# A change to a kernel

A Trainium2 kernel in raw Bass. Each change is traced through the code before it is run; then its result is given, and at the end why.

## The inputs

The reference program's inputs, by name, type and shape:

~~~text
L0_attn_x: float32 [1, 4096, 256]
L0_attn_ln_w: float32 [256]
L0_attn_ln_b: float32 [256]
L0_attn_W_in: float32 [256, 768]
L0_attn_conv_w: float32 [384, 3]
L0_attn_A: float32 [16, 16]
L0_attn_Bm: float32 [16, 384]
L0_attn_Cm: float32 [384, 16]
L0_attn_W_out: float32 [384, 256]
L0_ffn_sim_matrix: float32 [256, 16]
L0_ffn_gates: float32 [16]
L0_ffn_q_proj: float32 [16, 256, 128]
L0_ffn_k_proj: float32 [16, 256, 128]
L0_ffn_v_proj: float32 [16, 256, 128]
L0_ffn_o_proj: float32 [16, 128, 256]
L0_c: float32 [1, 256]
L0_wmod: float32 [256, 1536]
~~~

## The kernel

This version passes the check below. Parts that the changes do not touch are left out, as marked.

~~~python
from contextlib import ExitStack
import concourse.bass as bass
from concourse import mybir
F32 = mybir.dt.float32
F32R = mybir.dt.float32r
ALU = mybir.AluOpType
ACT = mybir.ActivationFunctionType
AX_X = mybir.AxisListType.X
def adaln_block_kernel(nc, x, ln_w, ln_b, w_in, conv_w, a_mat, a_mat_t, bm_t, cm_t, w_out,
                       sim, gates, q_proj, k_proj, v_proj, o_proj, cond, wmod, out):
    P = 128
    N, C = x.shape
# ... lines 13 to 15 left out
    S = a_mat.shape[0]
    TAPS = conv_w.shape[1]
    E, _, H = q_proj.shape
    BT = 512
    TT = BT // P
    NB = N // BT
    NT = N // P
    KG = N // BT
# ... lines 24 to 27 left out
    GT = BT * S // P
# ... lines 29 to 31 left out
    qk_dram = nc.dram_tensor("qk_scratch", (P, 2, N), F32).ap()
# ... lines 33 to 37 left out
    def upto(i, p, per, k=0):
        return i * (2 * per) + (p * per + k)
    def wait(eng, sem, value):
        if not isinstance(value, int) or value > 0:
            eng.wait_ge(sem, value)
    class Link:
# ... lines 44 to 48 left out
        def done(self, ins):
            ins.then_inc(self.sem, 1)
            self.n += 1
        def wait(self):
            self.eng.wait_ge(self.sem, self.base + self.n)
# ... lines 54 to 61 left out
    def following(i, p):
        return (i, 1) if p == 0 else (i + 1, 0)
    nc.disable_value_cache = True
    with ExitStack() as whole:
# ... lines 66 to 69 left out
        def sem(name):
            return whole.enter_context(nc.semaphore(name))
        sb = alloc(whole)
        ident = sb("ident", [P, P])
        ones_f = sb("ones_f", [P, P])
        ones_r = sb("ones_r", [1, P], F32R)
        modv = sb("modv", [P, 6, C])
        w_all = sb("w_all", [P, NT, E])
        inv_sum = sb("inv_sum", [P, TT, 1])
        mx = sb("mx", [P, TT, KG])
        ps = whole.enter_context(nc.psum_tensor("ps", [P, 8, 512], F32))
# ... lines 81 to 95 left out
        k_t = carve([N])
        v_all = carve([NT, H])
# ... lines 98 to 126 left out
        k_hi = memory_r[:, 0:N]
        q_hi = memory_r[:, N:N + 2 * BT].rearrange("p (q n) -> p q n", q=2)
# ... lines 129 to 167 left out
        acc = w_stage[:, 0:2 * H3].rearrange("p (a n) -> p a n", a=2)
        qk_st = w_stage[:, 2 * H3:2 * H3 + 4 * P].rearrange("p (a b n) -> p a b n", a=2, b=2)
# ... lines 170 to 222 left out
        u_ready = sem("u_ready")
        r_ready = sem("r_ready")
        bu_mm = sem("bu_mm")
# ... lines 226 to 236 left out
        x2_out = sem("x2_out")
# ... lines 238 to 249 left out
        xlo_ready = sem("xlo_ready")
# ... lines 251 to 254 left out
        w_ready = sem("w_ready")
        moe_mm = sem("moe_mm")
        moe_acc = sem("moe_acc")
        qk_mm = sem("qk_mm")
        qk_ready = sem("qk_ready")
        qk_out = [sem("qk_out0"), sem("qk_out1")]
        v_out = [sem("v_out0"), sem("v_out1")]
        kv_in = [sem(f"kv_in{g}") for g in range(NB)]
        q_in = sem("q_in")
        q_hi_ready = sem("q_hi_ready")
        k_hi_ready = sem("k_hi_ready")
        max_mm = sem("max_mm")
        max_red = sem("max_red")
# ... lines 268 to 270 left out
        MOE_BANKS, QK_BANK = 4, 7
        X0, X1, X2 = 4, 5, 6
        DVE_A, DVE_B, POOL_A, POOL_B = 4, 23, 2, 2
# ... lines 274 to 284 left out
        def tiles(i, p, t=0, n=1):
            return bass.ds(i * (2 * TT) + p * TT + t, n)
# ... lines 287 to 290 left out
        with nc.Block() as block:
            @block.sync
            def _(sp):
# ... lines 294 to 309 left out
                for dst, src in params:
                    sp.dma_start(dst, src).then_inc(params_in, 16)
# ... lines 312 to 339 left out
                def x2_store(i, p):
                    sp.wait_ge(x2_ready, upto(i, p, 1, 1))
                    sp.dma_start(tok_view(x2_dram)[:, tiles(i, p, 0, TT), :], x2).then_inc(x2_out, 16)
                def x_load(i, p):
                    sp.wait_ge(r_ready, upto(i, p, 1, 0))
                    sp.dma_start(xt, xv[:, tiles(i, p, 0, TT), :]).then_inc(x_in, 16)
# ... lines 346 to 355 left out
                def slot(i, p, ahead):
                    if ahead >= 2:
                        x_load(i + 1, p)
                    if ahead >= 1:
                        states_round(*following(i, p))
                        x2_store(*following(i, p))
# ... lines 362 to 368 stand in the diff
                                sp.wait_ge(xlo_ready, NB)
                                sp.wait_ge(w_ready, NB)
                                sp.wait_ge(moe_mm, (NB - 1) * STEPS)
                                sp.wait_ge(u_ready, NB)
                                sp.wait_ge(bu_mm, NB)
                            for n in range(2):
                                sp.wait_ge(qk_out[n], 16 * (g + 1) * TT // 2)
                                sp.wait_ge(v_out[n], 16 * (g + 1) * TT // 2)
                            sp.dma_start(k_t[:, g * BT:(g + 1) * BT], qk_dram[:, 1, g * BT:(g + 1) * BT]
                                         ).then_inc(kv_in[g], 16)
                            sp.dma_start(v_all[:, g * TT:(g + 1) * TT, :],
                                         v_dram.rearrange("(n p) h -> p n h", p=P)[:, g * TT:(g + 1) * TT, :]
                                         ).then_inc(kv_in[g], 16)
                            if g == 0:
                                sp.dma_start(q_st[:, 0], qk_dram[:, 0, 0:BT]).then_inc(q_in, 16)
                            if g == NB // 2:
                                sp.wait_ge(q_hi_ready, 1)
                                sp.dma_start(q_st[:, 1], qk_dram[:, 0, BT:2 * BT]).then_inc(q_in, 16)
                slots(sp, slot)
            @block.gpsimd
            def _(pool):
# ... lines 390 to 394 left out
                nc.gpsimd.memset(ones_f[:], 1.0).then_inc(pool_const, 1)
# ... lines 396 to 423 left out
                def residual(i, p):
                    pool.wait_ge(n2_ready, upto(i, p, 1, 1))
                    ga = modv[:, 2:3, :].to_broadcast([P, TT, C])
                    nc.gpsimd.tensor_tensor(hb, hb, ga, ALU.mult).then_inc(h_scaled, 1)
                    wait(pool, x2_out, upto(i, p, 16, 0))
                    wait(pool, h2_ready, upto(i, p, 1, 0))
                    pool.wait_ge(h_scaled, upto(i, p, 1, 1))
                    nc.gpsimd.tensor_tensor(x2, xt, hb, ALU.add).then_inc(r_ready, 1)
                def conv_out(i, p):
                    pool.wait_ge(csig_ready, upto(i, p, 1, 1))
                    nc.gpsimd.tensor_tensor(sg, sg, cv, ALU.mult).then_inc(u_ready, 1)
                def row_norms(i, p):
                    pool.wait_ge(sumsq_ready, upto(i, p, 1, 1))
                    wait(pool, w_ready, upto(i, p, 1, 0))
# ... lines 438 to 443 left out
                    nc.gpsimd.tensor_tensor(xt_lo[p], h2t, xt_hi[p].bitcast(F32), ALU.subtract
                                            ).then_inc(xlo_ready, 1)
# ... lines 446 to 464 left out
            def _(act):
# ... lines 466 to 471 left out
                nc.scalar.copy(win_hi, win).then_inc(win_hi_ready, 1)
                nc.scalar.copy(cm_parts[:], cm_ld).then_inc(cm_hi_ready, 1)
                act.wait_ge(mod_mm, 1)
                nc.scalar.copy(modv[:, 3], ps[:, X1, C:2 * C])
                nc.scalar.copy(modv[:, 2], ps[:, X1, 0:C]).then_inc(mod_copied, 1)
                def split_w(e0, e1):
                    for e in range(e0, e1):
                        act.wait_ge(w_in_sem[e % W_BUFS], 16 * 3 * (e // W_BUFS + 1))
                        nc.scalar.copy(w_hi[:, :, e], w_staged[e % W_BUFS]).then_inc(w_hi_ready, 1)
# ... lines 481 to 489 left out
                def project_out(i, p, first=False):
                    wait(act, conv_ready, upto(i, p, 1, 0))
                    wait(act, u_ready, upto(i, p, 1, 0))
# ... lines 493 to 496 left out
                    else:
                        nc.scalar.copy(data[:, :, 0:TAPS - 1], data[:, :, BT:BT + TAPS - 1]).then_inc(halo_ready, 1)
                        act.wait_ge(halo_ready, upto(i, p, 1, 0))
                    for f in range(2 * FI):
                        act.wait_ge(proj_mm, upto(i, p, 2 * FI, f + 1))
                        src = ps[:, X0 + (f + 2) % 3, :]
                        if f < FI:
                            nc.scalar.copy(data[:, f, TAPS - 1:], src)
                            nc.scalar.mul(cv[:, f], src, cw[:, f, TAPS - 1:TAPS]).then_inc(proj_evac, 1)
                        else:
                            if f == FI:
                                wait(act, out_mm, upto(i, p, 1, 0))
                            nc.scalar.activation(gy[:, f - FI], src, ACT.Sigmoid).then_inc(proj_evac, 1)
                def conv_sigmoid(i, p):
                    act.wait_ge(conv_ready, upto(i, p, 1, 1))
                    wait(act, bu_mm, upto(i, p, 1, 0))
                    act.wait_ge(ht_lo_ready, upto(i, p, 1, 1))
                    nc.scalar.activation(sg, cv, ACT.Sigmoid).then_inc(csig_ready, 1)
                def bu_store(i, p):
                    act.wait_ge(bu_mm, upto(i, p, 1, 1))
                    wait(act, bu_out, upto(i, p, 16, 0))
                    nc.scalar.copy(bu[:], ps[0:S, X1, :]).then_inc(bu_ready, 1)
# ... lines 519 to 529 left out
                def x_parts(i, p):
                    act.wait_ge(h2_transposed, upto(i, p, 1, 1))
                    act.wait_ge(sumsq_ready, upto(i, p, 1, 1))
                    src = ps[:, X1:X1 + 2, :]
# ... lines 534 to 537 left out
                    nc.scalar.copy(xt_hi[p], src).then_inc(h2t_ready, 1)
                def exp(i, p):
                    act.wait_ge(shifted_ready, upto(i, p, 1, 1))
                    nc.scalar.activation(shifted[:], shifted[:], ACT.Exp).then_inc(exp_ready, 1)
                def evacuate(i, p, t):
                    act.wait_ge(qk_mm, upto(i, p, TT, t + 1))
                    wait(act, qk_out[t % 2], upto(i, p, 16 * TT // 2, 16 * (t // 2)))
                    nc.scalar.copy(qk_st[:, t % 2], ps[:, QK_BANK, 0:2 * P].rearrange("p (a n) -> p a n", a=2)
                                   ).then_inc(qk_ready, 1)
                    act.wait_ge(qk_ready, upto(i, p, TT, t + 1))
# ... lines 548 to 553 stand in the diff
                conv_sigmoid(0, 0)
                split_w(3, 6)
                bu_store(0, 0)
                split_w(6, 9)
                def pieces(ahead, c, a, tile):
                    if ahead >= 2:
                        hidden(*a)
                    tile(0)
                    if ahead >= 2:
# ... lines 563 to 578 left out
                def slot(i, p, ahead):
                    if ahead:
                        pieces(ahead, following(i, p), (i + 1, p), lambda t: evacuate(i, p, t))
                    else:
                        act.wait_ge(q_in, 16)
                        act.wait_ge(moe_mm, (NB - 1) * STEPS)
                        nc.scalar.copy(q_hi[:, 0], q_st[:, 0]).then_inc(q_hi_ready, 1)
                        for t in range(TT):
                            for g in (2 * t, 2 * t + 1):
                                if g < NB - 1:
# ... lines 589 to 598 stand in the diff
                link, more = Link(dve, dve_a, DVE_A), Link(dve, dve_b, DVE_B)
                taps = Link(dve, conv_link, TAPS - 2)
                tt, tr, ts = nc.vector.tensor_tensor, nc.vector.tensor_reduce, nc.vector.tensor_scalar
                def split_w(e0, e1):
                    for e in range(e0, e1):
                        dve.wait_ge(w_hi_ready, e + 1)
                        tt(w_lo[:, :, e], w_staged[e % W_BUFS], w_hi[:, :, e].bitcast(F32), ALU.subtract
                           ).then_inc(w_lo_ready, 1)
                def stats(src, n, chain):
# ... lines 608 to 610 left out
                    chain.wait()
# ... lines 612 to 629 left out
                def norm_piece(n, i, p):
# ... lines 631 to 645 left out
                    else:
                        wait(dve, bu_mm, upto(i, p, 1, 0))
# ... lines 648 to 681 left out
                def gate_times_y(i, p):
                    dve.wait_ge(y_mm, upto(i, p, 1, 1))
                    dve.wait_ge(proj_evac, upto(i, p, 2 * FI, 2 * FI))
                    tt(gy, gy, ps[:, X0:X0 + FI, :], ALU.mult).then_inc(gy_ready, 1)
# ... lines 686 to 688 left out
                def x2_piece(n, i, p):
                    if n == 0:
# ... lines 691 to 693 left out
                        tt(x2, x2, out_ps, ALU.add).then_inc(x2_ready, 1)
# ... lines 695 to 699 left out
                    elif n == 2:
                        more.wait()
# ... lines 702 to 710 left out
                    else:
                        more.wait()
# ... lines 713 to 716 left out
                def route_piece(n, i, p):
# ... lines 718 to 778 left out
                    else:
                        link.wait()
                        nc.vector.tensor_copy(w_all[:, tiles(i, p, 0, TT), :], w_cur[:, p]).then_inc(w_ready, 1)
# ... lines 782 to 795 left out
                def max_piece(n):
                    g, t = divmod(n, TT)
                    dve.wait_ge(max_mm, n + 1)
                    tr(mx[:, t, g:g + 1], ps[:, X0 + n % 2, :], AX_X, ALU.max).then_inc(max_red, 1)
                def pow_copy(k):
                    dve.wait_ge(pow_mm, k)
                    nc.vector.tensor_copy(powers[:, k, pad:], ps[:, QK_BANK, 0:P])
                    nc.vector.tensor_copy(powers_t[:, k % 2], ps[:, QK_BANK, P:2 * P]).then_inc(pow_ready, 1)
# ... lines 804 to 826 left out
                ts(col_inv[:], ps[:, QK_BANK, 0:E], 1e-24, None, ALU.max).then_inc(col_ss, 1)
# ... lines 828 to 832 left out
                tt(win_lo, win, win_hi.bitcast(F32), ALU.subtract).then_inc(win_free, 1)
# ... lines 834 to 837 left out
                tt(xt_lo[1], ht, xt_hi[1].bitcast(F32), ALU.subtract).then_inc(ht_lo_ready, 1)
# ... lines 839 to 859 left out
                tt(sg, sg, cv, ALU.mult).then_inc(u_ready, 1)
# ... lines 861 to 865 left out
                tt(wout[:], wout[:], modv[:, 2:3, :].to_broadcast([P, FI, C]), ALU.mult).then_inc(wout_ready, 1)
# ... lines 867 to 888 left out
                def slot(i, p, ahead):
                    c, a = following(i, p), (i + 1, p)
                    dve.wait_ge(w_ready, upto(i, p, 1, 1))
                    for s in range(STEPS):
                        t, e = divmod(s, E)
                        dve.wait_ge(moe_mm, upto(i, p, STEPS, s + 1))
# ... lines 895 to 901 stand in the diff
                            nc.vector.scalar_tensor_tensor(out=dst, in0=src, scalar=w, in1=dst,
                                                           op0=ALU.mult, op1=ALU.add).then_inc(moe_acc, 1)
                        if ahead:
                            if s in DVE_PIECES:
                                kind, n = DVE_PIECES[s]
                                piece(n, kind, c, a, ahead)
# ... lines 908 to 917 left out
            def _(pe):
# ... lines 919 to 930 left out
                def next_power(k):
# ... lines 932 to 934 left out
                    nc.tensor.matmul(ps[:, QK_BANK, P:2 * P], m, mt, start=True, stop=True).then_inc(pow_mm, 1)
# ... lines 936 to 942 left out
                def project(f, i, p):
                    if f == 0:
                        pe.wait_ge(ht_lo_ready, upto(i, p, 1, 1))
                        wait(pe, x2_ready, upto(i, p, 1, 0))
                    wait(pe, proj_evac, upto(i, p, 2 * FI, f - 2))
                    cols = slice(f * P, (f + 1) * P)
                    for k in range(KC):
                        for n, (a, b) in enumerate(((win_hi, xt_hi), (win_hi, xt_lo), (win_lo, xt_hi))):
                            ins = nc.tensor.matmul(ps[:, X0 + (f + 2) % 3, :], a[:, k, cols], b[1 - p][:, k, :],
                                                   start=(k == 0 and n == 0), stop=(k == KC - 1 and n == 2))
                    ins.then_inc(proj_mm, 1)
                def input_term(i, p):
                    pe.wait_ge(u_ready, upto(i, p, 1, 1))
# ... lines 956 to 960 left out
                    ins.then_inc(bu_mm, 1)
                def carry_piece(i, p):
                    pe.wait_ge(w_ready, upto(i, p, 1, 0))
# ... lines 964 to 966 left out
                def scan_piece(k, i, p, first=False):
# ... lines 968 to 974 left out
                    src, dst = scan_s[k % 2], ps[:, X0, (k % 2) * GT:(k % 2 + 1) * GT]
# ... lines 976 to 1019 left out
                def max_piece(n):
                    g, t = divmod(n, TT)
                    if n == 0:
                        pe.wait_ge(q_hi_ready, 1)
                    pe.wait_ge(k_hi_ready, g + 1)
                    if n >= 2:
                        pe.wait_ge(max_red, n - 1)
                    nc.tensor.matmul(ps[:, X0 + n % 2, :], q_hi[:, 0, t * P:(t + 1) * P], k_hi[:, g * BT:(g + 1) * BT],
                                     start=True, stop=True).then_inc(max_mm, 1)
# ... lines 1029 to 1057 left out
                def slot(i, p, ahead):
                    c, a = following(i, p), (i + 1, p)
                    pe.wait_ge(xlo_ready, upto(i, p, 1, 1))
# ... lines 1061 to 1106 left out
        PB = 3
        pf = sb("pf", [P, PB, BT])
        p_hi = sb("p_hi", [P, PB, BT], F32R)
        p_lo = sb("p_lo", [P, PB, BT], F32R)
        p_sum = carve([2, BT], at=2 * N + 2 * BT)
        ot_hi = sb("ot_hi", [P, 2, BT], F32R)
        ot_lo = sb("ot_lo", [P, 2, BT], F32R)
        neg_max = sb("neg_max", [P, TT])
        neg_row = sb("neg_row", [1, 2, BT], F32R)
        w_out_s = sb("w_out_s", [P, 2, TT, E])
        y = carve([2, C], at=2 * N + 4 * BT)
        yo = carve([2, C], at=2 * N + 4 * BT + 2 * C)
        x2b = sb("x2b", [P, TT, C])
# ... lines 1120 to 1130 left out
        pf_ready = sem("pf_ready")
        p_hi_ready = sem("p_hi_ready")
        p_lo_ready = sem("p_lo_ready")
        p_summed = sem("p_summed")
        pv_mm = sem("pv_mm")
        sum_mm = sem("sum_mm")
        inv_sum_ready = sem("inv_sum_ready")
        w_out_ready = sem("w_out_ready")
        ot_hi_ready = sem("ot_hi_ready")
        ot_lo_ready = sem("ot_lo_ready")
        o_mm = sem("o_mm")
        y_acc = sem("y_acc")
# ... lines 1143 to 1154 stand in the diff
            start()
            body(0, 0, True, False)
            body(0, 1, False, False)
            with eng.Fori(1, NB // 2 - 1) as i:
                body(i, 0, False, False)
                body(i, 1, False, False)
            body(NB // 2 - 1, 0, False, False)
            body(NB // 2 - 1, 1, False, True)
            finish()
        with nc.Block() as block:
            @block.sync
            def _(sp):
# ... lines 1167 to 1169 left out
                def outputs(i, p):
                    wait(sp, yo_ready, upto(i, p, TT, 0))
                    sp.dma_start(x2b[:], tok_view(x2_dram)[:, tiles(i, p, 0, TT), :]).then_inc(x2_in, 16)
                    for t in range(TT):
                        sp.wait_ge(yo_ready, upto(i, p, TT, t + 1))
                        sp.dma_start(ov[:, tiles(i, p, t), :], yo[:, t % 2:t % 2 + 1, :]).then_inc(out_done[t % 2], 16)
# ... lines 1176 to 1180 left out
                for n in range(2):
                    sp.wait_ge(out_done[n], 16 * NB * TT // 2)
            @block.gpsimd
            def _(pool):
                def finish_tile(i, p, t):
                    pool.wait_ge(y_acc, upto(i, p, TT * E, (t + 1) * E))
                    wait(pool, out_done[t % 2], upto(i, p, 16 * TT // 2, 16 * (t // 2)))
                    nc.gpsimd.tensor_tensor(yo[:, t % 2], y[:, t % 2], modv[:, 5], ALU.mult).then_inc(yo_scaled, 1)
                    if t == 0:
                        pool.wait_ge(x2_in, upto(i, p, 16, 16))
                    pool.wait_ge(yo_scaled, upto(i, p, TT, t + 1))
                    nc.gpsimd.tensor_tensor(yo[:, t % 2], yo[:, t % 2], x2b[:, t], ALU.add).then_inc(yo_ready, 1)
                def body(i, p, first, last):
                    for j in range(NT):
                        pool.wait_ge(pf_ready, upto(i, p, NT, j + 1))
                        if j == 0:
                            wait(pool, sum_mm, upto(i, p, 1, -1))
                            apart(pool)
                            nc.gpsimd.tensor_copy(p_sum[:, p], pf[:, 0]).then_inc(p_summed, 1)
                        else:
                            pool.wait_ge(p_summed, upto(i, p, NT, j))
                            nc.gpsimd.tensor_tensor(p_sum[:, p], p_sum[:, p], pf[:, j % PB], ALU.add
                                                    ).then_inc(p_summed, 1)
                        if not first and j % PAIRS == LAG + 1 and j >= PAIRS:
                            finish_tile(*before(i, p), j // PAIRS - 1)
# ... lines 1206 to 1213 stand in the diff
                def load_q(i, p):
                    act.wait_ge(q_lo_ready, upto(i, p, 1, -1))
                    act.dma_start(q_st[:, p], qk_dram[:, 0, bass.ds(i * (2 * BT) + p * BT, BT)]).then_inc(q_in, 16)
                def split_q(i, p):
# ... lines 1218 to 1236 stand in the diff
                        if more and j == PB:
                            load_q(i + 1, p)
                        if first and j % 2 == 1 and j // 2 < NB - 2:
                            split_v(j // 2 + 2)
                        if first and j == O_FROM:
                            act.wait_ge(o_in, 16)
# ... lines 1243 to 1248 stand in the diff
                        wait(act, pv_mm, upto(i, p, NT, j - PB + 1))
                        buf = j % PB
                        nc.scalar.activation(pf[:, buf], ps[:, S_BANK + j % 2, :], ACT.Exp, scale=SCALE
# ... lines 1252 to 1265 stand in the diff
                    dve.wait_ge(q_hi_ready, upto(i, p, 1, 1))
                    nc.vector.tensor_tensor(q_lo[:, p], q_st[:, p], q_hi[:, p].bitcast(F32), ALU.subtract
                                            ).then_inc(q_lo_ready, 1)
                def low_k(g):
                    dve.wait_ge(k_hi_ready, g + 1)
                    keys = slice(g * BT, (g + 1) * BT)
                    nc.vector.tensor_tensor(k_lo[:, keys], k_t[:, keys], k_hi[:, keys].bitcast(F32), ALU.subtract
                                            ).then_inc(k_lo_ready, 1)
                def low_v(g):
                    dve.wait_ge(v_hi_ready, g + 1)
                    keys = slice(g * TT, (g + 1) * TT)
                    nc.vector.tensor_tensor(v_lo[:, keys], v_all[:, keys], v_hi[:, keys].bitcast(F32), ALU.subtract
                                            ).then_inc(v_lo_ready, 1)
                def low_o(n):
                    dve.wait_ge(o_hi_ready, n + 1)
                    pair = slice(2 * n, 2 * n + 2)
                    nc.vector.tensor_tensor(o_lo[:, pair], o_stage[:, pair], o_hi[:, pair].bitcast(F32), ALU.subtract
                                            ).then_inc(o_lo_ready, 1)
# ... lines 1284 to 1290 stand in the diff
                    wait(dve, neg_mm, upto(i, p, 1, 0))
                    nc.vector.tensor_reduce(neg_max[:], mx[:], AX_X, ALU.max, negate=True).then_inc(neg_max_ready, 1)
                def start():
                    split_q(0, 0)
                    low_k(0)
                    for t in range(TT):
                        dve.wait_ge(max_mm, NT - TT + t + 1)
# ... lines 1298 to 1304 stand in the diff
                    wait(dve, pv_mm, upto(i, p, NT, j - PB + 1))
                    nc.vector.tensor_tensor(p_lo[:, j % PB], pf[:, j % PB], p_hi[:, j % PB].bitcast(F32),
                                            ALU.subtract).then_inc(p_lo_ready, 1)
                def accumulate(i, p, j):
                    t, pair = divmod(j, PAIRS)
                    dve.wait_ge(o_mm, upto(i, p, NT, j + 1))
                    for n in range(2):
                        e = 2 * pair + n
                        src, w = ps[:, Y_BANK + j % 2, n * C:(n + 1) * C], w_out_s[:, p, t, e:e + 1]
                        if e == 0:
                            wait(dve, yo_ready, upto(i, p, TT, t - 1))
                            nc.vector.tensor_scalar(y[:, t % 2], src, w, None, ALU.mult).then_inc(y_acc, 1)
                        else:
# ... lines 1318 to 1323 stand in the diff
                            (low_v if j % 2 else low_k)(j // 2 + 1)
                        if first and O_FROM < j <= O_FROM + E // 2:
                            low_o(j - O_FROM - 1)
# ... lines 1327 to 1351 stand in the diff
                def max_piece(i, p, j):
# ... lines 1353 to 1361 stand in the diff
                    wait(pe, neg_row_ready, upto(i, p, 1, 0))
                    for t in range(TT):
                        ins = nc.tensor.transpose(ps[0:1, NEG_BANK, t * P:(t + 1) * P], neg_max[:, t:t + 1], ident[:])
                    ins.then_inc(neg_mm, 1)
                def scores(i, p, j):
                    if j == 0:
                        pe.wait_ge(q_lo_ready, upto(i, p, 1, 1))
                        pe.wait_ge(neg_row_ready, upto(i, p, 1, 1))
                    wait(pe, p_hi_ready, upto(i, p, NT, j - 1))
                    keys, dst = slice(j * P, (j + 1) * P), ps[:, S_BANK + j % 2, :]
                    nc.tensor.matmul(dst, k_hi[:, keys], q_hi[:, p], start=True, stop=False)
                    nc.tensor.matmul(dst, k_hi[:, keys], q_lo[:, p], start=False, stop=False)
                    nc.tensor.matmul(dst, k_lo[:, keys], q_hi[:, p], start=False, stop=False)
                    nc.tensor.matmul(dst, ones_r[:], neg_row[:, p], start=False, stop=True).then_inc(s_mm, 1)
                def values(i, p, j):
                    if j == 0:
                        wait(pe, ot_lo_ready, upto(i, p, 1, -1))
                    pe.wait_ge(p_lo_ready, upto(i, p, NT, j + 1))
                    dst, buf = ps[:, O_BANK + p, :], j % PB
# ... lines 1381 to 1392 stand in the diff
                                               b[:, 2 * pair:2 * pair + 2].rearrange("p e c -> p (e c)"),
                                               start=(n == 0), stop=(n == 2))
                    ins.then_inc(o_mm, 1)
                def start():
                    pe.wait_ge(k_hi_ready, NB)
                    for t in range(TT):
                        nc.tensor.matmul(ps[:, MAX_BANK + t, :], q_hi[:, 0, t * P:(t + 1) * P], k_hi[:, N - BT:],
                                         start=True, stop=True).then_inc(max_mm, 1)
                    max_transposes(0, 0)
                def body(i, p, first, last):
                    for j in range(NT + LAG):
                        if first and j % TT == 0 and j < NT:
                            pe.wait_ge(k_lo_ready, j // TT + 1)
                        if first and j % TT == LAG:
                            pe.wait_ge(v_lo_ready, j // TT + 1)
# ... lines 1408 to 1431 stand in the diff
    import concourse.bacc as bacc
    from concourse.bass_utils import run_bass_kernel_spmd
    a = {name[3:]: np.asarray(value) for name, value in inputs.items()}
    n, c = a["attn_x"].shape[1:]
    by_column = lambda v: v.reshape(-1, 128).T
    laid = {
# ... lines 1438 to 1453 left out
~~~

## The check

Each version is built for the chip and then run in the instruction-level simulator with its race detector on. The run must end, and the outputs must be finite and agree with the reference within bounds. A version can fail by a data race, a semaphore race, a deadlock, NaN or inf, wrong values, a read of memory that it has not written, or a refusal by the build. The simulator fills memory that was never written with NaN and refuses most reads of bytes that still belong to an earlier tile.

## Change 1, to the kernel above

~~~diff
--- before.py
+++ after.py
@@ -362,7 +362,7 @@
                     if ahead >= 2:
                         scan_load(i + 1, p)
                     if ahead == 0:
-                        for g in range(NB):
+                        for g in range(NB - 1):
                             if g == 0:
                                 sp.wait_ge(h2t_ready, NB)
                                 sp.wait_ge(x2_out, 16 * NB)
@@ -548,6 +548,18 @@
                     cols = bass.ds(i * (2 * BT) + p * BT + t * P, P)
                     act.dma_start(qk_dram[:, :, cols], qk_st[:, t % 2]).then_inc(qk_out[t % 2], 16)
                     act.dma_start(v_dram[cols, :], acc[:, t % 2, 2 * H:]).then_inc(v_out[t % 2], 16)
+                def last_tile(t):
+                    tile, cols = NT - TT + t, slice(N - BT + t * P, N - BT + (t + 1) * P)
+                    act.wait_ge(qk_mm, tile + 1)
+                    act.wait_ge(qk_out[t % 2], 16 * (tile // 2))
+                    nc.scalar.copy(v_all[:, tile], acc[:, t % 2, 2 * H:])
+                    nc.scalar.copy(k_t[:, cols], ps[:, QK_BANK, P:2 * P])
+                    ins = nc.scalar.copy(k_hi[:, cols], ps[:, QK_BANK, P:2 * P])
+                    if t == TT - 1:
+                        ins.then_inc(k_hi_ready, 1)
+                    nc.scalar.copy(qk_st[:, t % 2, 0], ps[:, QK_BANK, 0:P]).then_inc(qk_ready, 1)
+                    act.wait_ge(qk_ready, tile + 1)
+                    act.dma_start(qk_dram[:, 0, cols], qk_st[:, t % 2, 0]).then_inc(qk_out[t % 2], 16)
                 split_w(0, 3)
                 hidden(0, 0)
                 project_out(0, 0, first=True)
@@ -589,10 +601,13 @@
                                     act.wait_ge(kv_in[g], 32)
                                     nc.scalar.copy(k_hi[:, g * BT:(g + 1) * BT], k_t[:, g * BT:(g + 1) * BT]
                                                    ).then_inc(k_hi_ready, 1)
-                            evacuate(i, p, t)
-                        for n in range(2):
-                            act.wait_ge(qk_out[n], 16 * NB * TT // 2)
-                            act.wait_ge(v_out[n], 16 * NB * TT // 2)
+                            if t == 0:
+                                act.wait_ge(x2_out, 16 * NB)
+                                act.wait_ge(xlo_ready, NB)
+                                act.wait_ge(w_ready, NB)
+                                act.wait_ge(u_ready, NB)
+                                act.wait_ge(bu_mm, NB)
+                            last_tile(t)
                 slots(act, slot)
             @block.vector
             def _(dve):
@@ -895,7 +910,10 @@
                         src, w, dst = ps[:, s % MOE_BANKS, 0:H3], w_cur[:, p, t, e:e + 1], acc[:, t % 2]
                         if e == 0:
                             wait(dve, qk_mm, upto(i, p, TT, t - 1))
-                            wait(dve, v_out[t % 2], upto(i, p, 16 * TT // 2, 16 * (t // 2)))
+                            if ahead or t < 2:
+                                wait(dve, v_out[t % 2], upto(i, p, 16 * TT // 2, 16 * (t // 2)))
+                            else:
+                                dve.wait_ge(qk_ready, NT - TT + t - 1)
                             ts(dst, src, w, None, ALU.mult).then_inc(moe_acc, 1)
                         else:
                             dve.wait_ge(moe_acc, upto(i, p, STEPS, s))
@@ -1143,12 +1161,32 @@
         yo_ready = sem("yo_ready")
         yo_scaled = sem("yo_scaled")
         x2_in = sem("x2_in")
+        tail_scaled = sem("tail_scaled")
+        tail_summed = sem("tail_summed")
+        tail_acc = sem("tail_acc")
+        tail_joined = sem("tail_joined")
         out_done = [sem("out_done0"), sem("out_done1")]
         S_BANK, MAX_BANK, O_BANK, Y_BANK, NEG_BANK = 0, 2, 3, 5, 7
+        MAX_BANKS = (MAX_BANK, NEG_BANK)
+        SUM_BANK = Y_BANK
+        MAX_AT, n = {}, 0
+        for j in range(NT):
+            MAX_AT[j] = [n + m for m in range(2 if j % 5 == 4 else 1) if n + m < NT]
+            n += len(MAX_AT[j])
+        MAX_DONE = max(j for j in range(NT) if MAX_AT[j]) + 1
         O_FROM = 2 * NB
         LAG = 2
         PAIRS = E // 2
         assert TT * PAIRS == NT and TT * KG == NT
+        ACT_PAIRS = (1, 3, 5)
+        act_part = p_sum[:, 0].rearrange("p (a c) -> p a c", a=2)
+        def by_act(j):
+            return j % PAIRS in ACT_PAIRS
+        def n_act(j):
+            return sum(by_act(m) for m in range(j))
+        def n_dve(j):
+            return j - n_act(j)
+        ADDS = 2 * len(ACT_PAIRS) - 1
         def before(i, p):
             return (i - 1, 1) if p == 0 else (i, 0)
         def cycle(eng, start, body, finish):
@@ -1206,8 +1244,23 @@
                     if not first:
                         finish_tile(*before(i, p), TT - 1)
                 def finish():
-                    for t in range(TT):
-                        finish_tile(NB // 2 - 1, 1, t)
+                    done = 0
+                    for j in range(NT):
+                        if not by_act(j):
+                            continue
+                        t, a = j // PAIRS, n_act(j)
+                        halves = [pf[:, a % PB, n * C:(n + 1) * C] for n in range(2)]
+                        total = act_part[:, t % 2]
+                        pool.wait_ge(tail_scaled, a + 1)
+                        if j % PAIRS == ACT_PAIRS[0]:
+                            wait(pool, tail_joined, t - 1)
+                            nc.gpsimd.tensor_tensor(total, halves[0], halves[1], ALU.add).then_inc(tail_summed, 1)
+                            done += 1
+                        else:
+                            for n in range(2):
+                                pool.wait_ge(tail_summed, done)
+                                nc.gpsimd.tensor_tensor(total, total, halves[n], ALU.add).then_inc(tail_summed, 1)
+                                done += 1
                 cycle(pool, lambda: None, body, finish)
             @block.scalar
             def _(act):
@@ -1218,19 +1271,20 @@
                     act.wait_ge(q_in, upto(i, p, 16, 16))
                     nc.scalar.copy(q_hi[:, p], q_st[:, p]).then_inc(q_hi_ready, 1)
                 def split_v(g):
-                    act.wait_ge(kv_in[g], 32)
+                    if g < NB - 1:
+                        act.wait_ge(kv_in[g], 32)
                     nc.scalar.copy(v_hi[:, g * TT:(g + 1) * TT], v_all[:, g * TT:(g + 1) * TT]).then_inc(v_hi_ready, 1)
                 def max_row(i, p):
                     act.wait_ge(neg_mm, upto(i, p, 1, 1))
                     nc.scalar.copy(neg_row[:, p], ps[0:1, NEG_BANK, :]).then_inc(neg_row_ready, 1)
                 def start():
-                    last_keys = slice(N - BT, N)
-                    act.wait_ge(kv_in[NB - 1], 32)
-                    nc.scalar.copy(k_hi[:, last_keys], k_t[:, last_keys]).then_inc(k_hi_ready, 1)
                     split_q(0, 1)
                     split_v(0)
                     split_v(1)
                     max_row(0, 0)
+                    for n in range(2):
+                        act.wait_ge(qk_out[n], 16 * NB * TT // 2)
+                        act.wait_ge(v_out[n], 16 * (NB - 1) * TT // 2)
                 def body(i, p, first, last):
                     more = not last and not (isinstance(i, int) and i == NB // 2 - 1)
                     for j in range(NT):
@@ -1243,6 +1297,8 @@
                         if first and O_FROM <= j < O_FROM + E // 2:
                             pair = slice(2 * (j - O_FROM), 2 * (j - O_FROM) + 2)
                             nc.scalar.copy(o_hi[:, pair], o_stage[:, pair]).then_inc(o_hi_ready, 1)
+                        if not last and j == MAX_DONE + 2:
+                            max_row(*following(i, p))
                         act.wait_ge(s_mm, upto(i, p, NT, j + 1))
                         wait(act, p_summed, upto(i, p, NT, j - PB + 1))
                         wait(act, p_lo_ready, upto(i, p, NT, j - PB + 1))
@@ -1252,14 +1308,29 @@
                                              ).then_inc(pf_ready, 1)
                         nc.scalar.activation(p_hi[:, buf], ps[:, S_BANK + j % 2, :], ACT.Exp, scale=SCALE
                                              ).then_inc(p_hi_ready, 1)
-                    if not last:
-                        max_row(*following(i, p))
+                    if more:
+                        split_q(i + 1, p)
                     act.wait_ge(pv_mm, upto(i, p, NT, NT))
                     wait(act, o_mm, upto(i, p, NT, -NT))
                     nc.scalar.copy(ot_hi[:, p], ps[:, O_BANK + p, :]).then_inc(ot_hi_ready, 1)
-                    if more:
-                        split_q(i + 1, p)
-                cycle(act, start, body, lambda: None)
+                def finish():
+                    act.wait_ge(w_out_ready, NB)
+                    act.wait_ge(p_summed, NB * NT)
+                    act.wait_ge(p_lo_ready, NB * NT)
+                    for j in range(NT):
+                        if not by_act(j):
+                            continue
+                        t, a = j // PAIRS, n_act(j)
+                        act.wait_ge(o_mm, (NB - 1) * NT + j + 1)
+                        if a >= PB:
+                            before_it = a - PB + 1
+                            act.wait_ge(tail_summed, 2 * before_it - (before_it + len(ACT_PAIRS) - 1) // len(ACT_PAIRS))
+                        for n in range(2):
+                            e = 2 * (j % PAIRS) + n
+                            ins = nc.scalar.mul(pf[:, a % PB, n * C:(n + 1) * C],
+                                                ps[:, Y_BANK + j % 2, n * C:(n + 1) * C], w_out_s[:, 1, t, e:e + 1])
+                        ins.then_inc(tail_scaled, 1)
+                cycle(act, start, body, finish)
             @block.vector
             def _(dve):
                 def split_q(i, p):
@@ -1284,7 +1355,7 @@
                 def max_piece(i, p, j):
                     dve.wait_ge(max_mm, upto(i, p, NT, j + 1))
                     t, g = divmod(j, KG)
-                    nc.vector.tensor_reduce(mx[:, t, g:g + 1], ps[:, MAX_BANK, :], AX_X, ALU.max
+                    nc.vector.tensor_reduce(mx[:, t, g:g + 1], ps[:, MAX_BANKS[j % 2], :], AX_X, ALU.max
                                             ).then_inc(max_red, 1)
                 def max_all(i, p):
                     dve.wait_ge(max_red, upto(i, p, NT, NT))
@@ -1298,7 +1369,6 @@
                         nc.vector.tensor_reduce(mx[:, t, KG - 1:KG], ps[:, MAX_BANK + t, :], AX_X, ALU.max
                                                 ).then_inc(max_red, 1)
                     max_all(0, 0)
-                    split_q(0, 1)
                     low_v(0)
                 def low_part(i, p, j):
                     dve.wait_ge(p_hi_ready, upto(i, p, NT, j + 1))
@@ -1318,6 +1388,17 @@
                             dve.wait_ge(y_acc, upto(i, p, TT * E, t * E + e))
                             nc.vector.scalar_tensor_tensor(out=y[:, t % 2], in0=src, scalar=w, in1=y[:, t % 2],
                                                            op0=ALU.mult, op1=ALU.add).then_inc(y_acc, 1)
+                def low_output(i, p):
+                    dve.wait_ge(ot_hi_ready, upto(i, p, 1, 1))
+                    nc.vector.tensor_tensor(ot_lo[:, p], ps[:, O_BANK + p, :], ot_hi[:, p].bitcast(F32),
+                                            ALU.subtract).then_inc(ot_lo_ready, 1)
+                def softmax_sums(i, p):
+                    dve.wait_ge(sum_mm, upto(i, p, 1, 1))
+                    nc.vector.reciprocal(inv_sum[:, :, 0], ps[:, SUM_BANK, 0:TT]).then_inc(inv_sum_ready, 1)
+                    dve.wait_ge(inv_sum_ready, upto(i, p, 1, 1))
+                    nc.vector.tensor_tensor(w_out_s[:, p], w_all[:, tiles(i, p, 0, TT), :],
+                                            inv_sum[:].to_broadcast([P, TT, E]), ALU.mult).then_inc(w_out_ready, 1)
+                    dve.wait_ge(w_out_ready, upto(i, p, 1, 1))
                 def body(i, p, first, last):
                     for j in range(NT + LAG):
                         if first and j // 2 < NB - 1:
@@ -1327,25 +1408,58 @@
                         if 1 <= j <= NT:
                             low_part(i, p, j - 1)
                         if not last and j < NT:
-                            max_piece(*following(i, p), j)
-                        if not first and j >= LAG:
-                            accumulate(*before(i, p), j - LAG)
-                    if not last:
-                        max_all(*following(i, p))
-                    dve.wait_ge(sum_mm, upto(i, p, 1, 1))
-                    nc.vector.reciprocal(inv_sum[:, :, 0], ps[:, MAX_BANK, 0:TT]).then_inc(inv_sum_ready, 1)
-                    dve.wait_ge(inv_sum_ready, upto(i, p, 1, 1))
-                    nc.vector.tensor_tensor(w_out_s[:, p], w_all[:, tiles(i, p, 0, TT), :],
-                                            inv_sum[:].to_broadcast([P, TT, E]), ALU.mult).then_inc(w_out_ready, 1)
-                    dve.wait_ge(ot_hi_ready, upto(i, p, 1, 1))
-                    nc.vector.tensor_tensor(ot_lo[:, p], ps[:, O_BANK + p, :], ot_hi[:, p].bitcast(F32),
-                                            ALU.subtract).then_inc(ot_lo_ready, 1)
-                    dve.wait_ge(w_out_ready, upto(i, p, 1, 1))
-                    if not last and not (isinstance(i, int) and i == NB // 2 - 1):
-                        split_q(i + 1, p)
+                            for n in MAX_AT[j]:
+                                max_piece(*following(i, p), n)
+                            if j == MAX_DONE:
+                                max_all(*following(i, p))
+                            if j == MAX_DONE + 1:
+                                split_q(*following(i, p))
+                        if not first:
+                            if j == 0:
+                                low_output(*before(i, p))
+                            if j == 1:
+                                softmax_sums(*before(i, p))
+                            if j >= LAG:
+                                accumulate(*before(i, p), j - LAG)
                 def finish():
+                    i, p = NB // 2 - 1, 1
+                    low_output(i, p)
+                    softmax_sums(i, p)
+                    chain = 0
+                    def join(t, chain):
+                        dve.wait_ge(tail_summed, (t + 1) * ADDS)
+                        dve.wait_ge(tail_acc, chain)
+                        nc.vector.tensor_tensor(y[:, t % 2], y[:, t % 2], act_part[:, t % 2], ALU.add
+                                                ).then_inc(tail_joined, 1)
+                        dve.wait_ge(tail_joined, t + 1)
+                        dve.wait_ge(out_done[t % 2], 16 * ((NT - TT + t) // 2))
+                        nc.vector.tensor_tensor(yo[:, t % 2], y[:, t % 2], modv[:, 5], ALU.mult).then_inc(yo_scaled, 1)
+                        if t == 0:
+                            dve.wait_ge(x2_in, 16 * NB)
+                        dve.wait_ge(yo_scaled, NT - TT + t + 1)
+                        nc.vector.tensor_tensor(yo[:, t % 2], yo[:, t % 2], x2b[:, t], ALU.add).then_inc(yo_ready, 1)
                     for j in range(NT):
-                        accumulate(NB // 2 - 1, 1, j)
+                        if by_act(j):
+                            continue
+                        t, pair = divmod(j, PAIRS)
+                        dve.wait_ge(o_mm, (NB - 1) * NT + j + 1)
+                        for n in range(2):
+                            e = 2 * pair + n
+                            src, w = ps[:, Y_BANK + j % 2, n * C:(n + 1) * C], w_out_s[:, 1, t, e:e + 1]
+                            if e == 0:
+                                if t < 2:
+                                    dve.wait_ge(yo_ready, NT - TT)
+                                else:
+                                    dve.wait_ge(yo_scaled, NT - TT + t - 1)
+                                nc.vector.tensor_scalar(y[:, t % 2], src, w, None, ALU.mult).then_inc(tail_acc, 1)
+                            else:
+                                dve.wait_ge(tail_acc, chain)
+                                nc.vector.scalar_tensor_tensor(out=y[:, t % 2], in0=src, scalar=w, in1=y[:, t % 2],
+                                                               op0=ALU.mult, op1=ALU.add).then_inc(tail_acc, 1)
+                            chain += 1
+                        if pair == 2 and t:
+                            join(t - 1, chain)
+                    join(TT - 1, chain)
                 cycle(dve, start, body, finish)
             @block.tensor
             def _(pe):
@@ -1353,9 +1467,8 @@
                     t, g = divmod(j, KG)
                     if j == 0:
                         pe.wait_ge(q_hi_ready, upto(i, p, 1, 1))
-                        wait(pe, inv_sum_ready, upto(i, p, 1, -1))
-                    wait(pe, max_red, upto(i, p, NT, j))
-                    nc.tensor.matmul(ps[:, MAX_BANK, :], q_hi[:, p, t * P:(t + 1) * P], k_hi[:, g * BT:(g + 1) * BT],
+                    wait(pe, max_red, upto(i, p, NT, j - 1))
+                    nc.tensor.matmul(ps[:, MAX_BANKS[j % 2], :], q_hi[:, p, t * P:(t + 1) * P], k_hi[:, g * BT:(g + 1) * BT],
                                      start=True, stop=True).then_inc(max_mm, 1)
                 def max_transposes(i, p):
                     pe.wait_ge(neg_max_ready, upto(i, p, 1, 1))
@@ -1381,12 +1494,24 @@
                     nc.tensor.matmul(dst, v_hi[:, j], p_hi[:, buf], start=(j == 0), stop=False)
                     nc.tensor.matmul(dst, v_lo[:, j], p_hi[:, buf], start=False, stop=False)
                     nc.tensor.matmul(dst, v_hi[:, j], p_lo[:, buf], start=False, stop=(j == NT - 1)).then_inc(pv_mm, 1)
-                def project(i, p, j):
+                def sums(i, p):
+                    pe.wait_ge(p_summed, upto(i, p, NT, NT))
+                    wait(pe, y_acc, upto(i, p, TT * E, 0))
+                    for t in range(TT):
+                        ins = nc.tensor.matmul(ps[:, SUM_BANK, t:t + 1], p_sum[:, p, t * P:(t + 1) * P],
+                                               ones_f[:, 0:1], start=True, stop=True)
+                    ins.then_inc(sum_mm, 1)
+                def project(i, p, j, tail=False):
                     t, pair = divmod(j, PAIRS)
                     if j == 0:
                         pe.wait_ge(ot_lo_ready, upto(i, p, 1, 1))
-                        pe.wait_ge(w_out_ready, upto(i, p, 1, 1))
-                    wait(pe, y_acc, upto(i, p, TT * E, 2 * (j - 1)))
+                        pe.wait_ge(inv_sum_ready, upto(i, p, 1, 1))
+                    if tail:
+                        if j >= 2:
+                            wait(pe, tail_acc, 2 * n_dve(j - 1))
+                            wait(pe, tail_scaled, n_act(j - 1))
+                    else:
+                        wait(pe, y_acc, upto(i, p, TT * E, 2 * (j - 1)))
                     rows, dst = slice(t * P, (t + 1) * P), ps[:, Y_BANK + j % 2, :]
                     for n, (a, b) in enumerate(((ot_hi, o_hi), (ot_hi, o_lo), (ot_lo, o_hi))):
                         ins = nc.tensor.matmul(dst, a[:, p, rows],
@@ -1408,24 +1533,22 @@
                         if j < NT:
                             scores(i, p, j)
                         if not last and j < NT:
-                            max_piece(*following(i, p), j)
+                            for n in MAX_AT[j]:
+                                max_piece(*following(i, p), n)
+                            if j == MAX_DONE + 1:
+                                max_transposes(*following(i, p))
+                        if not first and j == 1:
+                            sums(*before(i, p))
                         if not first and j >= LAG:
                             project(*before(i, p), j - LAG)
                         if j >= LAG:
                             values(i, p, j - LAG)
-                    if not last:
-                        max_transposes(*following(i, p))
-                        pe.wait_ge(max_red, upto(*following(i, p), NT, NT))
-                    pe.wait_ge(p_summed, upto(i, p, NT, NT))
-                    for t in range(TT):
-                        ins = nc.tensor.matmul(ps[:, MAX_BANK, t:t + 1], p_sum[:, p, t * P:(t + 1) * P],
-                                               ones_f[:, 0:1], start=True, stop=True)
-                    ins.then_inc(sum_mm, 1)
                     if first:
                         pe.wait_ge(o_lo_ready, E // 2)
                 def finish():
+                    sums(NB // 2 - 1, 1)
                     for j in range(NT):
-                        project(NB // 2 - 1, 1, j)
+                        project(NB // 2 - 1, 1, j, tail=True)
                 cycle(pe, start, body, finish)
 def kernel(**inputs):
     import numpy as np
~~~

### Trace

1. Hunks in order.
- SP loads k_t/v_all only for g < NB-1, so kv_in[NB-1] is unused.
- New ACT `last_tile` copies acc and bank 7 straight into v_all, k_t, k_hi and stores only q. It touches qk_mm, qk_out, qk_ready, k_hi_ready.
- The last ACT slot gains five waits and calls `last_tile`. The final qk_out/v_out waits go.
- The DVE acc overwrite waits on qk_ready for t ≥ 2 of the last slot.
- Four tail semaphores, MAX_BANKS (2, 7), SUM_BANK 5, MAX_AT, and act_part on p_sum[:, 0] are added.
- Pool finish sums pf halves into act_part.
- ACT: split_v and start change, max_row and split_q move, and a new finish writes pf.
- DVE: max banks alternate, split_q, low_output and softmax_sums move, and a new tail with join is added.
- PE: max banks alternate, sums goes to bank 5, and project gets tail waits.

2. Sizes. TT = 4. The loop `g in (2t, 2t+1)` covers eight groups, so NB = 8 is taken, giving NT = 32, PAIRS = 8, E = 16. A 512-column bank split in halves of C gives C = 256, so act_part is [2, 256] and fills BT exactly.

3. `last_tile` counts.
- Tile 28 waits qk_out[0] ≥ 224, which is 14 earlier stores. Tile 30 waits 240, which includes tile 28's store.
- Each wait precedes the next store on that semaphore, so one DMA is in flight per semaphore.
- k_hi_ready: groups 0..6 give 7 and tile 31 gives 8, which meets `pe.wait_ge(k_hi_ready, NB)`.
- Final totals are qk_out 256 and v_out 224, matching the waits in ACT start.

4. Can DVE overwrite acc before the v_all copy has read it?
- At t = 0 and 1 it waits v_out ≥ 3·64+32 = 224, which is reachable.
- At t = 2 it waits qk_ready ≥ 29, raised by the last copy of tile 28. At t = 3 it waits 30, raised for tile 29.
- The v_all copy stands earlier on the ScalarE queue. The Trainium skill, "PSUM — Partial Sum Buffer", states that this queue is strict FIFO and that the increment must sit on an engine instruction, which it does here.
- The k_t copy likewise precedes the k_hi increment that `low_k(7)` waits on.

5. Aliasing. ACT now carries SP's waits x2_out, xlo_ready, w_ready, u_ready, bu_mm, and moe_mm from earlier in the slot. Only h2t_ready is missing, and xlo_ready, raised by Pool's read of h2t, follows it. The carve offsets of k_t and v_all, and the lines that define w_stage (under qk_st) and o_stage, are left out, so overlap with last-slot buffers or the o load cannot be checked. The q re-read is ordered: `load_q` at j = 3 follows the qk_out ≥ 256 wait in start.

6. MAX_AT. Two pieces fall at j = 4, 9, 14, 19, 24, so 30 are issued after j = 24. Piece 30 is at j = 25 and piece 31 at j = 26, giving MAX_DONE = 27. DVE runs max_all at 27 and split_q at 28, PE transposes at 28, and ACT runs max_row at 29.

7. Banks 2 and 7.
- Piece n waits max_red ≥ base+n-1, so piece n-2 in the same bank has been reduced.
- Does piece 1 overwrite the neg row in bank 7? `scores(i, p, 0)` waits `neg_row_ready` for the current block before any piece is issued.
- The transposes wait `neg_max_ready`, which follows `max_red` ≥ base+32.
- Block 1, piece 0 waits 31, with 28+4 increments available.
- No cycle forms: PE piece 6 (j = 5) needs DVE piece 4, which needs `p_hi_ready` 4, max_mm 5 and counts that earlier work raises.

8. q ring, with b the block number.
- ACT split_q(b+2) ends body b, after `s_mm` base+32, so the readers of q_hi[p] are finished.
- DVE split_q(b+1) waits q_hi_ready ≥ b+2. That comes from ACT start for b = 0, and from body (2,1) for block 7.
- load_q(b+2) waits q_lo_ready ≥ b+1, raised at j = 28 of body b-1.
- The q_lo overwrite follows `p_hi_ready` of block b, hence all scores of block b-1.

9. Sums in bank 5.
- sums(b-1) waits y_acc ≥ 64(b-1), every accumulate of block b-2, which frees banks 5 and 6.
- project(·, 0) waits `inv_sum_ready`, so the reciprocal has read columns 0:4 first.
- The removed PE wait on w_out_ready is not needed, because DVE itself waits `w_out_ready` before accumulate.
- Pool's `sum_mm` ≥ b-1 is sums(b-2), issued at j = 1 of body b-1.
- values(·, 0) waits ot_lo_ready ≥ b-1, raised at j = 0 of body b-1.
- low_output(b-1) needs ACT's ot_hi copy, which itself waits on earlier PE work, behind the q_in wait of split_q.

10. Tail, PE and ACT.
- project j waits counts over m < j-1. At j = 2 that is tail_acc 2 and tail_scaled 0. At j = 3 it is tail_scaled 1. At j = 9 n_dve(8) = 5 gives tail_acc 10, which includes pair 7 in bank 6.
- At j = 0 and 1, sums waited y_acc ≥ 448.
- ACT writes pf after p_summed 256 and p_lo_ready 256.
- Ring waits for a = 3, 4, 5, 6, 9 are 1, 3, 5, 6, 11. Pool's cumulative adds after a = 0, 1, 2, 3, 6 are 1, 3, 5, 6, 11, so they agree.
- `nc.scalar.mul` reads PSUM with a [P,1] SBUF scale and writes SBUF, all of which ScalarE can access. Pool touches SBUF only.

11. Tail, Pool and DVE.
- act_part was last read by sums(6). The first Pool write follows tail_scaled, which follows o_mm ≥ 226, later on PE.
- Each total is first written whole by halves[0]+halves[1]. At t = 2 it waits tail_joined ≥ 1, raised by join(0) at j = 10.
- y at t < 2 waits yo_ready ≥ 28, all Pool tiles of block 6. At t = 2 it waits yo_scaled ≥ 29, from join(0).
- join waits tail_summed 5(t+1), out_done 224, 224, 240, 240, and x2_in 128.
- DVE increments yo_scaled and yo_ready only after all 28 Pool increments, so no wait can be met by mixed increments.
- Experts: DVE covers pairs 0, 2, 4, 6, 7 and ACT covers 1, 3, 5, so all sixteen are summed once.

12. Weighing. No printed line shows an unordered access, a count that cannot be met, or an illegal operand. The riskiest new access is the max matmul into bank 7, closed by `pe.wait_ge(neg_row_ready, upto(i, p, 1, 1))`. The remaining exposure is unprinted aliasing around the late qk_st store and the early k/v writes, which would appear as a data race. The forecast is a pass.

Verdict before the run: it passes the check (chance of passing: 64 in 100).

### Result

The version failed with a data race.

~~~text
RaceCondition: Single-core race (core 0)
WRITE(pf) without proper synchronization with prior op READ(pf) which is Pool instruction #162, but this WRITE is only synchronized with Pool instructions through #161.
Prior Instruction I-10674 :  PL TensorTensor wait:S[p_summed]>=30 out=[dt.float32@memory_set+9216:[[12032, 128], [1, 512]]] in=[dt.float32@memory_set+9216:[[12032, 128], [1, 512]], dt.float32@pf_set:[[1536, 128], [1, 512]]] op=AluOpType.add  update:S[p_summed]++1
Current Instruction I-12187 : ACT Activation wait:S[pv_mm]>=30 out=[dt.float32@pf_set:[[1536, 128], [1, 512]]] in=[dt.float32@ps_set:[[4096, 128], [1, 512]], 0, 0.08838834764831845, 0] func=ActivationFunctionType.Exp  update:S[pf_ready]++1
~~~

## Trying a fix

The prior Pool read waits `p_summed` >= 30 and reads `pf[:, 0]`: tile 30 of block 0. The current write is ACT's Exp for tile 0 of block 1, whose `j - PB + 1` gives 32 - 2 = 30 for `pv_mm` and `p_summed` alike, so only tiles 0 to 29 are counted. `buf = j % PB` restarts per block, and 32 is no multiple of 3: buffers 0 and 1 were last used by tiles 30 and 31, needing 31 and 32. Formerly PE waited for all of `p_summed` before the next block's scores, so `s_mm` covered this. Moving that wait into `sums`, after `scores` at j = 1, exposed both tiles. ACT must wait for the whole previous block there. Clamping its own wait leaves `sums` late; `pv_mm` and `p_lo_ready` stay covered by the `pv_mm` wait ending each body.

~~~diff
--- before.py
+++ after.py
@@ -1301,5 +1301,5 @@
                             max_row(*following(i, p))
                         act.wait_ge(s_mm, upto(i, p, NT, j + 1))
-                        wait(act, p_summed, upto(i, p, NT, j - PB + 1))
+                        wait(act, p_summed, upto(i, p, NT, max(j - PB + 1, 0)))
                         wait(act, p_lo_ready, upto(i, p, NT, j - PB + 1))
                         wait(act, pv_mm, upto(i, p, NT, j - PB + 1))
~~~

Tiles 0 and 1 of each later block now wait for every Pool read of the block before; tile 2 already did, and block 0 still waits for nothing. The count is reachable: Pool's last sums need `pf_ready` increments already made, and its `sum_mm` and `finish_tile` waits rest on earlier steps. No space is added. The main risk is a second fault, hidden so far, in the reordered blocks or the tail, which the run had not reached. Chance of passing: 76 in 100.

The patched version passed the check.

The run confirms that the race on `pf` is gone and that no second fault shows under the check; the patched version was not run on a chip. The patch cures the fault. At j = 0 it waits for 32 adds where 31 would do, so that Exp gives up its overlap with the `p_summed` add of tile 31; at j = 1 the 32 is exact. The change is otherwise kept whole, and the printed lines show no other place to mend.

## Why change 1 failed

The deciding rule comes from the code: a compute engine's overwrite of a ring slot that other engines read must wait for the slot's last reader, also across a block boundary. Before the change that order came only through TensorE's wait ahead of `scores`. A chip can be harmed too (not run): the Trainium skill, "Trainium Architecture — The Big Picture", says engines synchronize only through semaphores, so a late add would put the wrong tile into `p_sum`.

The trace in hindsight. No step visited the `pf` ring in `body`. Step 9 followed the moved block, "sums(b-1) waits y_acc ≥ 64(b-1)", and examined the removed `w_out_ready` wait. It passed over `pe.wait_ge(p_summed, upto(i, p, NT, NT))`, which moved with the block, and never asked what that wait had ordered at its old place. The unchanged ScalarE waits at `j - PB + 1` were never examined.

Step 12's "No printed line shows an unordered access" is therefore false. The counts in steps 3, 6 and 10 recount correctly, and the patched version alters only ScalarE's `p_summed` wait. Step 12 is also wrong to leave unprinted aliasing as the remaining exposure, since the race lies in printed lines.

To carry over. When a wait is moved later, for instance from the end of a loop body into the next pass, list what it ordered for other engines through the instructions behind it. For a ring indexed `j % depth` where j restarts and the trip count is not a multiple of the depth, recount each slot's last reader across the block boundary.
